# A change to a kernel

A Trainium2 kernel in raw Bass. Each change is traced through the code before it is run; then its result is given, and at the end why.

## The inputs

From the reference program:

~~~python
kernel_name = 'mk_flamingo_gated_d2_seqx_r8_ea9c28'
~~~

The reference program's inputs, by name, type and shape:

~~~text
x: float32 [4, 256, 256]
ctx_1024: float32 [4, 256, 128]
g_xattn: float32 [2]
g_ffn: float32 [2]
L0_xattn_in_proj_w: float32 [256, 128]
L0_xattn_conv_w: float32 [256, 4]
L0_xattn_conv_b: float32 [256]
L0_xattn_x_proj_w: float32 [40, 256]
L0_xattn_dt_proj_w: float32 [256, 8]
L0_xattn_dt_proj_b: float32 [256]
L0_xattn_A_log: float32 [256, 16]
L0_xattn_D: float32 [256]
L0_ffn_gate_w: float32 [14, 256]
L0_ffn_cls_w: float32 [14, 256]
L0_ffn_extra_scale: float32 [14]
L0_ffn_extra_bias: float32 [14]
L0_ffn_wg: float32 [14, 176, 256]
L0_ffn_wu: float32 [14, 176, 256]
L0_ffn_wd: float32 [14, 256, 176]
L0_ffn_sg: float32 [352, 256]
L0_ffn_su: float32 [352, 256]
L0_ffn_sd: float32 [256, 352]
L1_xattn_in_proj_w: float32 [256, 128]
L1_xattn_conv_w: float32 [256, 1, 4]
L1_xattn_conv_b: float32 [256]
L1_xattn_x_proj_w: float32 [40, 256]
L1_xattn_dt_proj_w: float32 [256, 8]
L1_xattn_dt_proj_b: float32 [256]
L1_xattn_A_log: float32 [256, 16]
L1_xattn_D: float32 [256]
L1_ffn_router_w: float32 [16, 256]
L1_ffn_router_bias: float32 [16]
L1_ffn_Wu: float32 [16, 256, 128]
L1_ffn_Wg: float32 [16, 256, 128]
L1_ffn_Wd: float32 [16, 128, 256]
L1_ffn_Su: float32 [1, 256, 256]
L1_ffn_Sg: float32 [1, 256, 256]
L1_ffn_Sd: float32 [1, 256, 256]
~~~

## The kernel

This version passes the check below. Parts that the changes do not touch are left out, as marked.

~~~python
from contextlib import ExitStack
import concourse.bass as bass
from concourse import mybir
import numpy as np
F32 = mybir.dt.float32
BF16 = mybir.dt.bfloat16
F32R = mybir.dt.float32r
U32 = mybir.dt.uint32
ALU = mybir.AluOpType
ACT = mybir.ActivationFunctionType
AX_X = mybir.AxisListType.X
P = 128
NB = 4
UNITS = 2 * NB
L = 256
D = 256
DCTX = 128
NH = D // P
NS = 16
DR = 8
TAPS = 4
NQ = NS // 2
GRP = 32
EXPERTS = (14, 16)
INTER = (176, 128)
SHARED = (352, 256)
PIECE = 256
HIDDEN = tuple(EXPERTS[y] * INTER[y] + SHARED[y] for y in range(2))
NP = tuple(HIDDEN[y] // PIECE for y in range(2))
WIDE = NH * 2 * PIECE
BLOCKS = 4
BT = 2 * L
EPS = 1e-5
SMALL = 16 * 6
GU_BANKS = 3
CONSTS = 5
ROUTER_STEPS = 16
SP_STEPS = 4
AFTER_SOFTPLUS = 6
LAST = {"S": 13, "first": 2 * NP[0] + 1, "L0": 2 * NP[0] + 1, "L1": 2 * NP[1] + 1, "L1 last": 2 * NP[1] + 1,
        "M": 2 * NP[1] + 1}
def scans(now, ahead):
    return [(half, 0, NQ - len(now) + i) for i, half in enumerate(now)] + [
        (half, 1, i) for i, half in enumerate(ahead)]
SCAN = {"S": scans(range(NQ), []), "first": scans([0, 2, 4, 6, 8, 10, 12, 13], [17, 19, 20]),
        "L0": scans([0, 2, 5, 7, 10], [15, 17, 20]), "L1": scans([0, 2, 4, 6, 8], [12, 14, 16]),
        "L1 last": scans([0, 2, 4, 6, 8], []), "M": []}
AHEAD = 3
FETCH = {kind: [(max(half - 1, 0), ahead, q) for half, ahead, q in SCAN[kind]
                if ahead or q != AHEAD or kind in ("S", "first")] +
               [(LAST[kind], 1, AHEAD) for half, ahead, q in SCAN[kind] if (ahead, q) == (1, 0)] for kind in SCAN}
BREP = {kind: [(max(half - (kind not in ['S']), 0), ahead, q) for half, ahead, q in FETCH[kind]] for kind in SCAN}
B_BY_VECTOR = {"S": [(0, q) for q in range(NQ)], "first": [(0, 0), (0, 1), (0, 2), (0, 6), (0, 7)], "L0": [],
               "L1": [], "L1 last": [], "M": []}
WEIGH = {kind: [(half + (kind != "S"), ahead, q) for half, ahead, q in SCAN[kind]] for kind in SCAN}
LAG = {'S': 1, 'first': 3, 'L0': 3, 'L1': 3, 'L1 last': 3, 'M': 0}
SUM = {kind: [(half + LAG[kind], ahead, q) for half, ahead, q in SCAN[kind]] for kind in SCAN}
GATE = {kind: max([half for half, ahead, q in SUM[kind] if not ahead] + [0]) for kind in SCAN}
TO_TURN = {'S': 1, 'first': 2, 'L0': 2, 'L1': 2, 'L1 last': 2, 'M': 0}
TURN_Y = {kind: GATE[kind] + TO_TURN[kind] for kind in SCAN}
TURN_X = {kind: TURN_Y[kind] + 2 for kind in SCAN}
LOGITS = {kind: TURN_X[kind] + 1 for kind in SCAN}
ROUTE = {kind: LOGITS[kind] + (kind != "S") for kind in SCAN}
BEGIN = {kind: GATE[kind] - 1 if (SCAN[kind] and SCAN[kind][-1][1]) else None for kind in SCAN}
PARTS = {"S": TURN_X["S"], "first": 2 * NP[0] - 1, "L0": 2 * NP[0] - 1, "L1": 2 * NP[1] - 1,
         "L1 last": 2 * NP[1] - 1, "M": None}
PREP = {0: [("conv", 1, 1)], 1: [("conv", 2, 0)], 2: [("proj", 1, 0)], 3: [("conv", 2, 1), ("dt", 1, 0)],
        4: [("conv", 3, 0)], 5: [("proj", 2, 0)], 6: [("conv", 3, 1), ("dt", 2, 0)], 8: [("proj", 3, 0)],
        9: [("dt", 3, 0)]}
EXP_AT, LN_AT = (0, 10), (1, 2)
SOFTPLUS_OUT = {(1, 3 + 2 * (g - 1) + i): [(g, (2 * i, 2 * i + 1))] for g in (1, 2, 3) for i in (0, 1)}
SPLIT_0 = {4: [(0, 0)], 7: [(0, 1)], 11: [(0, 2)]}
SPLIT_1 = {0: [(0, 3)], 2: [(0, 4)], 4: [(0, 5)], 10: [(0, 6)], 11: [(0, 7)], 13: [(0, 8)],
           15: [(0, 9)], 17: [(0, 10)]}
PK, at = {}, 0
for _name, _n in (("conv_b", NH), ("dt_b", NH), ("D", NH), ("A_log", NH * NS), ("xp", NH * P),
                  ("w_in", D), ("w_dt", D)):
    PK[_name] = (at, at + _n)
    at += _n
PKCOLS = at
RW = (2 * EXPERTS[0], EXPERTS[1])
def pieces_before(m, y):
    return NP[0] * m if y == 0 else NP[1] * m + NB * (NP[0] - NP[1])
def segments(y, j):
    out, f = [], j * PIECE
    while f < (j + 1) * PIECE:
        e = min(f // INTER[y], EXPERTS[y])
        end = (j + 1) * PIECE if e == EXPERTS[y] else min((e + 1) * INTER[y], (j + 1) * PIECE)
        out.append((f - j * PIECE, end - j * PIECE, e))
        f = end
    return out
def wait(eng, sem, value):
    if not isinstance(value, int) or value > 0:
        eng.wait_ge(sem, value)
def build(nc, x_in, ctx_in, pack_in, convw_in, gates_in, wide_in, down_in, router_in, rows_in, const_in,
          sel_in, out):
    with ExitStack() as stack:
        def sb(name, shape, dt=F32, on=stack):
            return on.enter_context(nc.sbuf_tensor(name, shape, dt))
        def ps(name, shape):
            return stack.enter_context(nc.psum_tensor(name, shape, F32))
        def sem(name):
            return stack.enter_context(nc.semaphore(name))
        x = sb("x", [P, NB, NH, D])
        down_w = sb("down_w", [P, NP[0], 2 * D])
        ident = sb("ident", [P, P])
        iota = sb("iota", [P, NS])
        sel = sb("sel", [P, 2 * NS], BF16)
        router_w = [sb(f"router_w{y}", [P, NH, RW[y]]) for y in range(2)]
        rows = sb("rows", [P, 2 * EXPERTS[0] + EXPERTS[1]])
        gates = sb("gates", [P, 4])
        gate_f = sb("gate_f", [P, 4])
        a_neg = sb("a_neg", [P, UNITS, NH, NS])
        d_col = sb("d_col", [P, UNITS, NH])
        minus_half = sb("minus_half", [P, NH])
        ones = sb("ones", [P, 1])
        eps = sb("eps", [P, NH])
        pause = sb("pause", [P, 1])
        u = sb("u", [P, NH, UNITS, L])
        delta = sb("delta", [P, NH, UNITS, L])
        bstack = sb("bstack", [P, UNITS, L], BF16)
        du = sb("du", [P, NH, L])
        a_now = sb("a_now", [P, NH, NS])
        decay = sb("decay", [P, 2, NH * 2 * L])
        state = sb("state", [P, 2, NH * 2 * L])
        b_now = sb("b_now", [P, 2, 2, L])
        c_now = sb("c_now", [P, 2, 2, L])
        acc = sb("acc", [P, NH, L])
        stat = [sb(f"{n}_stat", [P, NH, 6]) for n in "zx"]
        mv = [sb(f"{n}_mv", [P, NH, 2]) for n in "zx"]
        rstd = [sb(f"{n}_rstd", [P, NH]) for n in "zx"]
        normed = sb("normed", [P, NH, D])
        z_silu = sb("z_silu", [P, NH, L])
        xn_next = sb("xn_next", [P, NH, L])
        xn_hi = sb("xn_hi", [P, NH, L], F32R)
        xn_lo = sb("xn_lo", [P, NH, L], F32R)
        cw = [sb(f"cw{y}", [P, NH, EXPERTS[y] + 1]) for y in range(2)]
        cw_next = sb("cw_next", [P, NH, max(EXPERTS)])
        lg = sb("lg", [P, NH, 32])
        r_a = sb("r_a", [P, NH, NS])
        r_b = sb("r_b", [P, NH, NS])
        r_e = sb("r_e", [P, NH, NS])
        r_one = sb("r_one", [P, NH])
        r_sum = sb("r_sum", [P, NH])
        top = sb("top", [P, NH, 8])
        top_i = sb("top_i", [P, NH, 8], U32)
        top_f = sb("top_f", [P, NH, 8])
        mask = sb("mask", [P, NH, NS])
        th = sb("th", [P, NH, PIECE])
        hid = sb("hid", [P, 2, NH, PIECE])
        hid_t = sb("hid_t", [P, 2, NH, P])
        with ExitStack() as early:
            sb("place0", [P, 2 * WIDE], on=early)
            convw = [sb(f"convw{y}", [P, TAPS, D], on=early) for y in range(2)]
            w_taps = [sb(f"w_taps{y}", [P, TAPS, D], on=early) for y in range(2)]
            v_th = sb("v_th", [P, NH, BT], on=early)
            v_half = sb("v_half", [P, NH, BT], on=early)
            ctx_t = sb("ctx_t", [P, NB, L + TAPS - 1], on=early)
            pack = [sb(f"pack{y}", [P, PKCOLS], on=early) for y in range(2)]
            half_b = sb("half_b", [P, 2, NH], on=early)
            xdbl = sb("xdbl", [P, BT], on=early)
            rest = sb("rest", [P, BT], on=early)
            mid = sb("mid", [P, BT], BF16, on=early)
            sb("to_place6", [P, 4 * WIDE - NB * (L + TAPS - 1) - 2 * PKCOLS - 2 * NH - 5 * BT // 2], on=early)
            sp_q = sb("sp_q", [P, NH * BT], on=early)
            sp_w = sb("sp_w", [P, BLOCKS, NH * BT], on=early)
            sp_ln = sb("sp_ln", [P, BLOCKS, NH * BT], on=early)
        with ExitStack() as same_place:
            wide_raw = sb("wide_raw", [P, NP[0], 2, WIDE], on=same_place)
        wide_hl = sb("wide_hl", [P, NP[0], 2, WIDE], F32R)
        ps_gu = ps("ps_gu", [P, GU_BANKS, 512])
        ps_t = ps("ps_t", [P, 512])
        ps_out = ps("ps_out", [P, 512])
        ps_b = ps("ps_b", [P, 512])
        ps_c = ps("ps_c", [P, 512])
        ps_x = ps("ps_x", [P, 512])
        small_in = sem("small_in")
        rest_in = sem("rest_in")
        convw_in_s = [sem(f"convw_in{y}") for y in range(2)]
        x_loaded = sem("x_loaded")
        pack_in_s = [sem(f"pack_in{y}") for y in range(2)]
        ctx_in_s = [sem(f"ctx_in{i}") for i in range(2)]
        raw_in = [sem(f"raw_in{j}") for j in range(NP[0])]
        down_in_s = [sem(f"down_in{j}") for j in range(NP[0])]
        stored = sem("stored")
        const_set = sem("const_set")
        edge_set = sem("edge_set")
        gate_tanh = sem("gate_tanh")
        gate_ready = sem("gate_ready")
        a_exp = sem("a_exp")
        a_ready = sem("a_ready")
        half_b_ready = sem("half_b_ready")
        taps_ready = sem("taps_ready")
        conv_psum = sem("conv_psum")
        conv_read = sem("conv_read")
        u_ready = sem("u_ready")
        xdbl_psum = sem("xdbl_psum")
        xdbl_ready = sem("xdbl_ready")
        split_step = sem("split_step")
        dt_psum = sem("dt_psum")
        dt_read = sem("dt_read")
        exp_done = sem("exp_done")
        ln_done = sem("ln_done")
        softplus_step = sem("softplus_step")
        a_now_ready = sem("a_now_ready")
        du_ready = sem("du_ready")
        acc_init = sem("acc_init")
        brep_psum = sem("brep_psum")
        b_copied = sem("b_copied")
        crep_psum = sem("crep_psum")
        c_copied = sem("c_copied")
        weighted = sem("weighted")
        dbu_done = sem("dbu_done")
        decay_ready = sem("decay_ready")
        scan_done = sem("scan_done")
        acc_first = sem("acc_first")
        acc_done = sem("acc_done")
        stat_done = [sem(f"{n}_stat_done") for n in "zx"]
        mv_done = [sem(f"{n}_mv_done") for n in "zx"]
        eps_done = [sem(f"{n}_eps_done") for n in "zx"]
        rstd_done = [sem(f"{n}_rstd_done") for n in "zx"]
        normed_done = [sem(f"{n}_normed_done") for n in "zx"]
        z_tanh = sem("z_tanh")
        z_silu_done = sem("z_silu_done")
        gated_done = sem("gated_done")
        y_psum = sem("y_psum")
        x_gated = sem("x_gated")
        xn_psum = sem("xn_psum")
        xn_next_ready = sem("xn_next_ready")
        xn_hi_ready = sem("xn_hi_ready")
        xn_lo_ready = sem("xn_lo_ready")
        wide_hi_done = sem("wide_hi_done")
        wide_lo_done = sem("wide_lo_done")
        logits_psum = sem("logits_psum")
        logits_done = sem("logits_done")
        router_tanh = sem("router_tanh")
        router_exp_in = sem("router_exp_in")
        router_exp = sem("router_exp")
        router_step = sem("router_step")
        cw_ready = sem("cw_ready")
        gu_psum = sem("gu_psum")
        tanh_done = sem("tanh_done")
        silu_done = sem("silu_done")
        hid_done = sem("hid_done")
        hid_psum = sem("hid_psum")
        hid_t_ready = sem("hid_t_ready")
        down_done = sem("down_done")
        x_added = sem("x_added")
        def pk(y, name):
            a, b = PK[name]
            return pack[y][:, a:b]
        def flat(a):
            return a.rearrange("p b l -> p (b l)")
        def of_block(a, g):
            return a[:, :, 2 * g:2 * g + 2]
        def split_at(k, half):
            at = {0: SPLIT_0, 1: SPLIT_1, NB: {2 * j + 5: [(1, j)] for j in range(NP[1])}}
            return at[k].get(half, []) if k in at else []
        def blocks_for(k):
            return 1 if isinstance(k, int) and k < 2 else BLOCKS
        def nth_split(y, j):
            return NP[0] * y + j
        block = stack.enter_context(nc.Block())
        def times_b(eng, s, q):
# ... lines 265 to 267 left out
            else:
                eng.wait_ge(b_copied, NQ * (s - 1) + q + 1)
                b = b_now[:, q % 2]
            if q == 0:
                eng.wait_ge(du_ready, s + 1)
            wait(eng, acc_done, NQ * s + q - 1)
            eng.tensor_tensor(
                state[:, q % 2].rearrange("p (h i l) -> p h i l", h=NH, i=2),
                du[:].unsqueeze(2).broadcast_to([P, NH, 2, L]),
                b.unsqueeze(1).broadcast_to([P, NH, 2, L]), ALU.mult).then_inc(dbu_done, 1)
        def b_bank(s, q):
            return ps_gu[:, 2] if isinstance(s, int) and s == 0 and q % 2 else ps_b[:]
        def stages(eng, stage):
            stage(0, "S", None, 0)
            stage(1, "first", 0, 0)
            with eng.Fori(2, NB) as k:
                stage(k, "L0", 0, 0)
            stage(NB, "L0", 0, 1)
            with eng.Fori(NB + 1, 2 * NB - 1) as k:
                stage(k, "L1", 1, 1)
            stage(2 * NB - 1, "L1 last", 1, 1)
            stage(2 * NB, "M", 1, None)
        def events(table, kind, half):
            return [(ahead, q) for at, ahead, q in table[kind] if at == half]
        @block.sync
        def _(sp):
            def of_block_pair(y):
                sp.dma_start(pack[y][:], pack_in[y]).then_inc(pack_in_s[y], 16)
                sp.dma_start(convw[y][:], convw_in[y:y + 1, :].broadcast_to([P, TAPS * D]).rearrange(
                    "p (k e) -> p k e", k=TAPS)).then_inc(convw_in_s[y], 16)
                sp.dma_start(ctx_t[:, 2 * y:2 * y + 2], ctx_in[:, 2 * y:2 * y + 2]).then_inc(ctx_in_s[y], 16)
# ... lines 299 to 308 left out
            def raw(y, j):
                sp.dma_start(wide_raw[:, j, 1], wide_in[y][j]).then_inc(raw_in[j], 16)
# ... lines 311 to 326 left out
            def down_again(j):
                sp.wait_ge(down_done, pieces_before(NB - 1, 0) + j + 1)
                sp.dma_start(down_w[:, j], down_in[1][j]).then_inc(down_in_s[j], 16)
# ... lines 330 to 339 left out
        def split_b(eng, g):
            bs = bstack[:, 2 * g:2 * g + 2].rearrange("p b l -> p (b l)")
            n = 4 * g
            eng.wait_ge(xdbl_ready, 2 * g + 2)
            eng.tensor_tensor(rest[:], xdbl[:], bs, ALU.subtract).then_inc(split_step, 1)
            eng.wait_ge(split_step, n + 1)
            eng.tensor_copy(mid[:], rest[:]).then_inc(split_step, 1)
            eng.wait_ge(split_step, n + 2)
            eng.tensor_copy(bs[2 * GRP:3 * GRP], mid[2 * GRP:3 * GRP]).then_inc(split_step, 1)
            eng.wait_ge(split_step, n + 3)
            eng.tensor_tensor(bs[3 * GRP:4 * GRP], rest[3 * GRP:4 * GRP], mid[3 * GRP:4 * GRP],
                              ALU.subtract).then_inc(split_step, 1)
# ... lines 352 to 371 left out
        def _(pool):
# ... lines 373 to 378 left out
            def times_c(s, q):
                pool.wait_ge(scan_done, NQ * s + q + 1)
                pool.wait_ge(c_copied, NQ * s + q + 1)
                pair = state[:, q % 2].rearrange("p (h i l) -> p h i l", h=NH, i=2)
                nc.gpsimd.tensor_tensor(pair, pair, c_now[:, q % 2].unsqueeze(1).broadcast_to([P, NH, 2, L]),
                                        ALU.mult).then_inc(weighted, 1)
            def inverse_std(i, k):
                pool.wait_ge(mv_done[i], NH * (k + 1))
                nc.gpsimd.tensor_tensor(rstd[i][:], mv[i][:, :, 1], eps[:], ALU.add).then_inc(eps_done[i], 1)
                pool.wait_ge(eps_done[i], k + 1)
                nc.gpsimd.tensor_tensor(rstd[i][:], rstd[i][:], minus_half[:], ALU.pow).then_inc(rstd_done[i], 1)
            def stage(k, kind, my, sy):
                for half in range(LAST[kind] + 1):
                    for ahead, q in events(FETCH, kind, half):
                        if (ahead, q) not in B_BY_VECTOR[kind]:
                            times_b(nc.gpsimd, k + ahead, q)
                    for ahead, q in events(WEIGH, kind, half):
# ... lines 396 to 414 left out
        def _(act):
# ... lines 416 to 428 left out
            def conv_out(g, h):
                act.wait_ge(conv_psum, 2 * g + h + 1)
                if g:
                    act.wait_ge(u_ready, 2 * (g - 1) + h + 1)
                b = half_b[:, g // 2, h:h + 1]
                nc.scalar.activation(v_th[:, h], ps_gu[:, h], ACT.Tanh, bias=b, scale=0.5)
                nc.scalar.activation(v_half[:, h], ps_gu[:, h], ACT.Identity, bias=b,
                                     scale=0.5).then_inc(conv_read, 1)
            def proj_out(g):
                act.wait_ge(xdbl_psum, g + 1)
                if g:
                    act.wait_ge(dt_psum, 2 * g)
                    act.wait_ge(split_step, 4 * g)
                nc.scalar.activation(xdbl[:], ps_out[:], ACT.Identity).then_inc(xdbl_ready, 1)
                nc.scalar.activation(bstack[:, 2 * g:2 * g + 2].rearrange("p b l -> p (b l)"),
                                     ps_out[:], ACT.Identity).then_inc(xdbl_ready, 1)
            def dt_out(g):
                y = g // 2
                for h in range(NH):
                    bank = ps_out if h else ps_t
                    act.wait_ge(dt_psum, 2 * g + h + 1)
                    b = pk(y, "dt_b")[:, h:h + 1]
                    nc.scalar.activation(flat(of_block(delta, g)[:, h]), bank[:], ACT.Relu, bias=b)
                    nc.scalar.activation(sp_w[:, g, h * BT:(h + 1) * BT], bank[:], ACT.Abs,
                                         bias=b).then_inc(dt_read, 1)
            def softplus_exp(g0, g1):
                w = sp_w[:, g0:g1].rearrange("p g f -> p (g f)")
                act.wait_ge(dt_read, 2 * g1)
                nc.scalar.activation(w, w, ACT.Exp, scale=-1.0).then_inc(exp_done, 1)
            def softplus_ln(g0, g1):
                act.wait_ge(exp_done, 1 + (g0 > 0))
                act.wait_ge(const_set, CONSTS)
                nc.scalar.activation(sp_ln[:, g0:g1].rearrange("p g f -> p (g f)"),
                                     sp_w[:, g0:g1].rearrange("p g f -> p (g f)"), ACT.Ln,
                                     bias=ones[:, 0:1]).then_inc(ln_done, 1)
# ... lines 464 to 470 left out
            def decays(s, q):
                wait(act, scan_done, NQ * s + q - 1)
                if q == 0:
                    act.wait_ge(softplus_step, SP_STEPS * blocks_for(s))
# ... lines 475 to 484 left out
            def copy_b(s, q):
                act.wait_ge(brep_psum, NQ * s + q + 1)
                wait(act, dbu_done, NQ * s + q - 1)
                nc.scalar.activation(b_now[:, q % 2].rearrange("p i l -> p (i l)"), ps_b[:],
                                     ACT.Identity).then_inc(b_copied, 1)
            def copy_c(s, q):
                act.wait_ge(crep_psum, NQ * s + q + 1)
                wait(act, weighted, NQ * s + q - 1)
                nc.scalar.activation(c_now[:, q % 2].rearrange("p i l -> p (i l)"), ps_c[:],
                                     ACT.Identity).then_inc(c_copied, 1)
            def first_sum(s):
                act.wait_ge(u_ready, 2 * blocks_for(s))
                wait(act, y_psum, s)
                for h in range(NH):
                    nc.scalar.activation(acc[:, h], u[:, h, s], ACT.Identity,
                                         scale=d_col[:, s, h:h + 1]).then_inc(acc_init, 1)
# ... lines 501 to 505 left out
                def tanh(j, t):
                    act.wait_ge(gu_psum, 2 * (base + j) + t + 1)
                    wait(act, hid_done, 2 * base + (2 * (j - 1) + t + 1 if j else 0))
                    nc.scalar.activation(th[:, t], ps_gu[:, (2 * j + t) % GU_BANKS, 0:PIECE], ACT.Tanh,
                                         scale=0.5).then_inc(tanh_done, 1)
                def turn(j):
                    act.wait_ge(hid_psum, base + j + 1)
                    wait(act, down_done, base + j)
                    nc.scalar.activation(hid_t[:].rearrange("p k t n -> p (k t n)"), ps_t[:],
                                         ACT.Identity).then_inc(hid_t_ready, 1)
# ... lines 516 to 572 left out
        def _(pe):
            def conv(g, h):
                y, b0 = g // 2, 2 * (g % 2)
                pe.wait_ge(taps_ready, y + 1)
                pe.wait_ge(ctx_in_s[g % 2], 16)
                if g:
                    pe.wait_ge(conv_read, 2 * (g - 1) + h + 1)
                for k in range(TAPS):
                    mm = pe.matmul(ps_gu[:, h], w_taps[y][:, k, h * P:(h + 1) * P],
                                   ctx_t[:, b0:b0 + 2, k:k + L], start=(k == 0), stop=(k == TAPS - 1))
                mm.then_inc(conv_psum, 1)
            def proj(g):
                y = g // 2
                pe.wait_ge(u_ready, 2 * g + 2)
                pe.wait_ge(pack_in_s[y], 16)
                if g:
                    pe.wait_ge(dt_read, 2 * g)
                for h in range(NH):
                    mm = pe.matmul(ps_out[:], pk(y, "xp")[:, h * P:(h + 1) * P],
                                   flat(of_block(u, g)[:, h]), start=(h == 0), stop=(h == 1))
                mm.then_inc(xdbl_psum, 1)
            def dt(g):
                pe.wait_ge(xdbl_ready, 2 * g + 2)
                for h in range(NH):
                    pe.matmul((ps_out if h else ps_t)[:], pk(g // 2, "w_dt")[0:GRP, h * P:(h + 1) * P], xdbl[0:GRP],
                              start=True, stop=True).then_inc(dt_psum, 1)
# ... lines 599 to 604 left out
            def brep(s, q):
# ... lines 606 to 608 left out
                elif q == 0 and isinstance(s, int) and s == 1:
                    pe.wait_ge(dbu_done, NQ)
                else:
                    wait(pe, b_copied, NQ * (s - 1) + q)
                for i in range(2):
                    mm = pe.matmul(b_bank(s, q)[:, i * L:(i + 1) * L],
# ... lines 615 to 617 left out
            def crep(s, q):
                pe.wait_ge(split_step, 4 * blocks_for(s))
                wait(pe, c_copied, NQ * s + q)
                for i in range(2):
                    n = NS + 2 * q + i
                    mm = pe.matmul(ps_c[:, i * L:(i + 1) * L], sel[:, n:n + 1].broadcast_to([P, P]),
                                   bstack[:, s, :], start=True, stop=True)
                mm.then_inc(crep_psum, 1)
            def turn4(bank, src, done):
                for t in range(NH):
                    for h in range(NH):
                        mm = pe.transpose(bank[:, t * D + h * P:t * D + (h + 1) * P],
                                          src[:, h, t * P:(t + 1) * P], ident[:])
                mm.then_inc(done, 1)
            def stage(k, kind, my, sy):
# ... lines 633 to 636 left out
                def gate_up(j, t):
# ... lines 638 to 641 left out
                    elif isinstance(k, int) and k == 1 and 2 * j + t == 2:
                        pe.wait_ge(dbu_done, NQ)
                    elif 2 * j + t >= GU_BANKS:
                        pe.wait_ge(hid_done, 2 * (base + j) + t + 1 - GU_BANKS)
# ... lines 646 to 653 left out
                def turn(j):
                    pe.wait_ge(hid_done, 2 * (base + j) + 2)
                    wait(pe, hid_t_ready, base + j)
                    for blk in range(2):
                        for t in range(NH):
                            o = (blk * 2 + t) * P
                            mm = pe.transpose(ps_t[:, o:o + P], hid[:, j % 2, t, blk * P:(blk + 1) * P], ident[:])
                    mm.then_inc(hid_psum, 1)
                def down_product(j):
                    pe.wait_ge(hid_t_ready, base + j + 1)
                    pe.wait_ge(down_in_s[j], 16 * (my + 1))
                    if j == 0:
                        wait(pe, x_added, m)
                    for t in range(NH):
                        for blk in range(2):
                            mm = pe.matmul(ps_out[:, t * D:(t + 1) * D], hid_t[:, blk, t],
                                           down_w[:, j, blk * D:(blk + 1) * D],
                                           start=(j == 0 and blk == 0 and t == 0),
                                           stop=(j == np_ - 1 and blk == 1 and t == 1), skip_group_check=True)
                    mm.then_inc(down_done, 1)
                def of_s(half):
                    for ahead, q in events(BREP, kind, half):
                        brep(k + ahead, q)
                    for ahead, q in events(SCAN, kind, half):
                        crep(k + ahead, q)
                    if half == TURN_Y[kind]:
# ... lines 680 to 716 left out
        def _(dve):
            def taps(y):
                dve.wait_ge(convw_in_s[y], 16)
                dve.wait_ge(pack_in_s[y], 16)
                nc.vector.tensor_tensor(w_taps[y][:], pk(y, "w_in").unsqueeze(1).broadcast_to([P, TAPS, D]),
                                        convw[y][:], ALU.mult).then_inc(taps_ready, 1)
            def silu_conv(g, h):
                dve.wait_ge(conv_read, 2 * g + h + 1)
                nc.vector.scalar_tensor_tensor(out=flat(of_block(u, g)[:, h]), in0=v_th[:, h],
                                               scalar=1.0, in1=v_half[:, h], op0=ALU.add,
                                               op1=ALU.mult).then_inc(u_ready, 1)
# ... lines 728 to 739 left out
            def hold():
                nc.vector.memset(pause[:], 0.0)
            def stats(i, k, b):
                hold()
                for t in range(NH):
                    nc.vector.bn_stats(stat[i][:, t], x[:, b, t]).then_inc(stat_done[i], 1)
                dve.wait_ge(stat_done[i], NH * (k + 1))
                hold()
                for t in range(NH):
                    nc.vector.bn_aggr(mv[i][:, t], stat[i][:, t]).then_inc(mv_done[i], 1)
            def normalise(i, k, b):
                dve.wait_ge(mv_done[i], NH * (k + 1))
                dve.wait_ge(rstd_done[i], k + 1)
                for t in range(NH):
                    nc.vector.tensor_scalar(normed[:, t], x[:, b, t], mv[i][:, t, 0:1], rstd[i][:, t:t + 1],
                                            ALU.subtract, ALU.mult).then_inc(normed_done[i], 1)
# ... lines 756 to 759 left out
                def chain(ins):
                    step[0] += 1
                    ins.then_inc(router_step, 1)
                    dve.wait_ge(router_step, base + step[0])
                def over(a):
                    return a.unsqueeze(2).broadcast_to([P, NH, ne])
# ... lines 766 to 822 left out
            def take_weights(s, sy):
                dve.wait_ge(router_step, ROUTER_STEPS * (s + 1))
                nc.vector.tensor_copy(cw[sy][:, :, 0:EXPERTS[sy]], cw_next[:, :, 0:EXPERTS[sy]]).then_inc(cw_ready, 1)
            def begin(s):
                dve.wait_ge(softplus_step, SP_STEPS * blocks_for(s))
                dve.wait_ge(u_ready, 2 * blocks_for(s))
                wait(dve, dbu_done, NQ * s)
                nc.vector.tensor_tensor(du[:], delta[:, :, s], u[:, :, s], ALU.mult).then_inc(du_ready, 1)
                dve.wait_ge(a_ready, 1)
                wait(dve, decay_ready, NQ * s)
                nc.vector.tensor_copy(a_now[:], a_neg[:, s]).then_inc(a_now_ready, 1)
            def scan(s, q):
                dve.wait_ge(dbu_done, NQ * s + q + 1)
                dve.wait_ge(decay_ready, NQ * s + q + 1)
                nc.vector.tensor_tensor_scan(state[:, q % 2], decay[:, q % 2], state[:, q % 2], 0.0,
                                             ALU.mult, ALU.add).then_inc(scan_done, 1)
            def add_up(s, q):
                pair = state[:, q % 2].rearrange("p (h i l) -> p h i l", h=NH, i=2)
                dve.wait_ge(weighted, NQ * s + q + 1)
                if q == 0:
                    dve.wait_ge(acc_init, NH * (s + 1))
                else:
                    dve.wait_ge(acc_done, NQ * s + q)
                nc.vector.tensor_tensor(acc[:], acc[:], pair[:, :, 0], ALU.add).then_inc(acc_first, 1)
                dve.wait_ge(acc_first, NQ * s + q + 1)
                nc.vector.tensor_tensor(acc[:], acc[:], pair[:, :, 1], ALU.add).then_inc(acc_done, 1)
            def stage(k, kind, my, sy):
# ... lines 850 to 852 left out
                np_ = NP[my] if on else 0
                first = isinstance(k, int) and k == 0
                if son:
                    b = k - NB * sy
                def silu_gate(j, t):
                    dve.wait_ge(tanh_done, 2 * (base + j) + t + 1)
                    nc.vector.scalar_tensor_tensor(out=th[:, t], in0=th[:, t], scalar=1.0,
                                                   in1=ps_gu[:, (2 * j + t) % GU_BANKS, 0:PIECE], op0=ALU.add,
                                                   op1=ALU.mult).then_inc(silu_done, 1)
                def hidden(j, t):
                    dve.wait_ge(silu_done, 2 * (base + j) + t + 1)
                    if j == 0:
                        dve.wait_ge(cw_ready, m + 1)
                    wait(dve, hid_psum, base + (j - 1 if j else 0))
                    for f0, f1, e in segments(my, j):
                        ins = nc.vector.scalar_tensor_tensor(
                            out=hid[:, j % 2, t, f0:f1],
                            in0=ps_gu[:, (2 * j + t) % GU_BANKS, PIECE + f0:PIECE + f1],
                            scalar=cw[my][:, t, e:e + 1], in1=th[:, t, f0:f1], op0=ALU.mult, op1=ALU.mult)
                    ins.then_inc(hid_done, 1)
                def gate():
                    dve.wait_ge(z_silu_done, k + 1)
                    dve.wait_ge(acc_done, NQ * (k + 1))
                    nc.vector.scalar_tensor_tensor(out=acc[:], in0=acc[:], scalar=gate_f[:, sy:sy + 1],
                                                   in1=z_silu[:], op0=ALU.mult, op1=ALU.mult).then_inc(gated_done, 1)
                def update_x():
                    dve.wait_ge(y_psum, k + 1)
                    nc.vector.tensor_tensor(x[:, b].rearrange("p t e -> p (t e)"), x[:, b].rearrange("p t e -> p (t e)"),
                                            ps_x[:], ALU.add).then_inc(x_gated, 1)
                    dve.wait_ge(x_gated, k + 1)
                if kind in ("S", "first"):
                    begin(k)
                for half in range(LAST[kind] + 1):
# ... lines 886 to 888 left out
                    if son:
                        if half == 1:
# ... lines 891 to 894 left out
                            stats(0, k, b)
                    for ahead, q in events(SCAN, kind, half):
                        if first:
                            times_b(nc.vector, k + ahead, q)
                    if j < np_:
# ... lines 900 to 902 left out
                    for ahead, q in events(SUM, kind, half):
                        if not first:
                            add_up(k + ahead, q)
                    for ahead, q in events(SCAN, kind, half):
                        if (ahead, q) in B_BY_VECTOR[kind] and not first:
                            times_b(nc.vector, k + ahead, q)
                        scan(k + ahead, q)
                    if isinstance(k, int):
                        for g, steps in SOFTPLUS_OUT.get((k, half), []):
                            softplus_end(g, steps)
                    if first and half == 0:
                        taps(1)
                    if first and half == 0:
                        silu_conv(1, 0)
                    if first:
                        for what, g, h in PREP.get(half - 1, []):
                            if what == "conv":
# ... lines 920 to 926 left out
                    for ahead, q in events(SUM, kind, half):
                        if first:
                            add_up(k + ahead, q)
                    if half == GATE[kind]:
# ... lines 931 to 955 left out
def kernel(**inp):
# ... lines 957 to 962 left out
    def halves(a):
        return a.reshape(NH, P, -1).transpose(1, 0, 2)
    def packed(y):
        g = lambda n: v[f"L{y}_xattn_{n}"]
        proj = g("x_proj_w").T
        w_dt = np.concatenate([g("dt_proj_w").T, zeros((P - DR, D), np.float32)], 0)
        parts = [halves(g("conv_b")[:, None]), halves(g("dt_proj_b")[:, None]), halves(g("D")[:, None]),
                 halves(g("A_log")), halves(np.concatenate([proj[:, :DR], zeros((D, GRP - DR), np.float32)] + [proj[:, DR:]] * 3, 1)),
                 g("in_proj_w").T, w_dt]
        return np.ascontiguousarray(np.concatenate([p.reshape(P, -1) for p in parts], 1))
    def expert_weights(gate, up, down):
        n = gate.shape[1] // PIECE
        w = np.stack([gate, up], 1).reshape(NH, P, 2, n, PIECE).transpose(3, 1, 0, 2, 4).reshape(n, P, -1)
        d = down.reshape(n, 2, P, D).transpose(0, 2, 1, 3).reshape(n, P, -1)
        return w, d
# ... lines 978 to 990 left out
    const = np.concatenate([np.eye(P, dtype=np.float32), np.tile(np.arange(NS, dtype=np.float32), (P, 1))], 1)
# ... lines 992 to 1003 left out
    aps = {n: nc.dram_tensor(n, a.shape, _mybir.dt.from_np(a.dtype), kind="ExternalInput").ap()
           for n, a in arrays.items()}
    out = nc.dram_tensor("out", (NB, P, NH, D), _mybir.dt.float32, kind="ExternalOutput").ap()
# ... lines 1007 to 1013 left out
~~~

## The check

Each version is built for the chip and then run in the instruction-level simulator with its race detector on. The run must end, and the outputs must be finite and agree with the reference within bounds. A version can fail by a data race, a semaphore race, a deadlock, NaN or inf, wrong values, a read of memory that it has not written, or a refusal by the build. The simulator fills memory that was never written with NaN and refuses most reads of bytes that still belong to an earlier tile.

## Change 1, to the kernel above

~~~diff
--- before.py
+++ after.py
@@ -42,8 +42,8 @@
 def scans(now, ahead):
     return [(half, 0, NQ - len(now) + i) for i, half in enumerate(now)] + [
         (half, 1, i) for i, half in enumerate(ahead)]
-SCAN = {"S": scans(range(NQ), []), "first": scans([0, 2, 4, 6, 8, 10, 12, 13], [17, 19, 20]),
-        "L0": scans([0, 2, 5, 7, 10], [15, 17, 20]), "L1": scans([0, 2, 4, 6, 8], [12, 14, 16]),
+SCAN = {"S": scans(range(NQ), []), "first": scans([0, 2, 4, 6, 8, 10, 12, 14], [17, 19, 21]),
+        "L0": scans([0, 3, 6, 9, 11], [15, 18, 21]), "L1": scans([0, 2, 4, 6, 8], [12, 15, 17]),
         "L1 last": scans([0, 2, 4, 6, 8], []), "M": []}
 AHEAD = 3
 FETCH = {kind: [(max(half - 1, 0), ahead, q) for half, ahead, q in SCAN[kind]
@@ -53,7 +53,7 @@
 B_BY_VECTOR = {"S": [(0, q) for q in range(NQ)], "first": [(0, 0), (0, 1), (0, 2), (0, 6), (0, 7)], "L0": [],
                "L1": [], "L1 last": [], "M": []}
 WEIGH = {kind: [(half + (kind != "S"), ahead, q) for half, ahead, q in SCAN[kind]] for kind in SCAN}
-LAG = {'S': 1, 'first': 3, 'L0': 3, 'L1': 3, 'L1 last': 3, 'M': 0}
+LAG = {'S': 1, 'first': 2, 'L0': 2, 'L1': 2, 'L1 last': 2, 'M': 0}
 SUM = {kind: [(half + LAG[kind], ahead, q) for half, ahead, q in SCAN[kind]] for kind in SCAN}
 GATE = {kind: max([half for half, ahead, q in SUM[kind] if not ahead] + [0]) for kind in SCAN}
 TO_TURN = {'S': 1, 'first': 2, 'L0': 2, 'L1': 2, 'L1 last': 2, 'M': 0}
~~~

### Trace

1. Hunks.
 - SCAN: "first" moves q7 from 13 to 14, and the last ahead scan from 20 to 21. L0 becomes 0,3,6,9,11 with ahead 15,18,21. L1's ahead scans become 12,15,17.
 - LAG: 3 becomes 2 for first, L0, L1 and L1 last.
 - Through the derived tables FETCH, BREP, WEIGH, SUM, GATE, TURN_*, LOGITS, ROUTE and BEGIN, these touch `state[:, q % 2]`, `b_now`, `c_now`, `decay`, `acc`, banks `ps_b`/`ps_c`, and the counts `dbu_done`, `scan_done`, `weighted`, `acc_done`, `b_copied`. Shapes do not change.

2. Does every event still fall inside its stage? NP = (2816/256, 2304/256) = (11, 9), so LAST is 23 for first/L0 and 19 for L1. Ahead sums land at 19,21,23 (first), 17,20,23 (L0) and 14,17,19 (L1). WEIGH ends at 22, 22, 18. Nothing is dropped.

3. GATE: first 14+2 = 16, L0 11+2 = 13, both as before. L1 and L1 last go from 11 to 10, so TURN_Y = 12, TURN_X = 14, LOGITS = 15, ROUTE = 16, all below 19. BEGIN is 15, 12, 9, each after that stage's last own scan (14, 11, 8). The begin call site is left out.

4. Can the two state slots deadlock? `wait(eng, acc_done, NQ * s + q - 1)` makes product q need sum q-2.
 - L0: q5 is fetched at 5 and needs sum q3 at 2; ahead q0, fetched at 14, needs sum q6 at 11; ahead q2, fetched at 20, needs ahead sum q0 at 17.
 - L1: ahead q1, fetched at 14, needs sum q7 at 10; q2, fetched at 16, needs ahead sum q0 at 14.
 - The q3 fetched at LAST needs ahead sum q1: 21 against 23 in first, 20 against 23 in L0, 17 against 19 in L1.
 - The next stage's q4 needs ahead sum q2, at 23 or 19 of the previous stage. Every needed sum sits earlier on the vector queue, so no cycle shows.

5. `acc` reuse: ahead sum q0 comes at 19, 17, 14, after TURN_Y at 18, 15, 12. `add_up` waits `acc_init, NH * (s + 1)`, and `first_sum` waits `y_psum, s`; those waits order the overwrite. The ACT call position is left out.

6. `dbu_done` has two producers in "first": B_BY_VECTOR gives q 0,1,2,6,7 to the vector engine, Pool makes 3,4,5. Both use `.then_inc(dbu_done, 1)`, and `scan` waits only for the count `NQ * s + q + 1`. Is q2 (vector) still finished before q3 (Pool) may increment?

7. Take s = 1. Vector's loop runs `if not first: add_up(...)` before the loop holding `times_b(nc.vector, ...)` and `scan`. Half 4 holds scan q2.
 - Before: sum q1 was at 2+3 = 5, so the vector queue read times_b q2, scan q2 (waiting 11), then add_up q1.
 - After: sum q1 is at 2+2 = 4, so the queue reads add_up q1, times_b q2, scan q2.

8. Pool's q3 product is fetched at half 5. Its printed waits are `b_copied` >= 4 and `acc_done` >= 8+3-1 = 10. Count 10 is met by add_up q1, formerly behind scan q2 and now ahead of q2's product. Pool's preceding work on the state slots is WEIGH q1 at half 3 (needs scan q1); WEIGH q2 at half 5 follows FETCH in the loop.

9. Could `b_copied` hold Pool back? `copy_b(1,3)` waits `dbu_done` >= 8+3-1 = 10, met by products q0 and q1. It also needs brep q3, whose printed general wait is b_copied 8*0+3 = 3, the copy of q2's B; that copy is no completion of q2's product. A line of brep is left out, but the printed waits contain nothing on product q2.

10. So once `acc_done` = 10, vector product q2 into `state[:, 0]` and Pool product q3 into `state[:, 1]` run unordered. With `dbu_done` at 10, either one can make it 11. Scan q2's wait for 11 may be met by Pool's increment while q2's product is unfinished. Queue order does not rescue it: the Trainium skill's VectorE page says the pipeline drain does not make a same-engine read-after-write safe without a semaphore.

11. Other handovers: q5 (Pool) to q6 (vector at 12) is guarded by scan q5 at half 10 on the vector queue. Vector q7 to ahead q0 is guarded by begin's `wait(dve, dbu_done, NQ * s)` and `du_ready`. q3 to q4 both run on Pool. Only q2/q3 opens.

12. Ranking: no cycle, dropped event or shape fault appears. The q2/q3 pair leaves a wait on `dbu_done` that two unordered increments can satisfy, on every schedule as an ordering fact; the stale read of `state[:, 0]` is its consequence. The forecast is a semaphore race in stage "first", half 4.

Verdict before the run: it fails with a semaphore race (chance of passing: 8 in 100).

### Result

The version failed with a semaphore race.

~~~text
SemaphoreRace: Pool (I-230) increments semaphore 159:dbu_done from 11 to 12 and is not ordered after DVE (I-5123)'s wait for it >= 11, which can be met by DVE (I-5121) (incremented it to 11) and also by this update: on hardware the wait may pass after either.
~~~

## Trying a fix

Steps 6 to 10 already found it. The message's Pool increment from 11 to 12 is product q3 of s = 1; its DVE update to 11 is product q2, and the wait for 11 is scan q2's. A repair can place Pool's increment after the vector engine's, which `times_b` can do itself.

~~~diff
--- before.py
+++ after.py
@@ -272,4 +272,6 @@
                 eng.wait_ge(du_ready, s + 1)
             wait(eng, acc_done, NQ * s + q - 1)
+            if isinstance(s, int) and s == 1:
+                eng.wait_ge(dbu_done, NQ + q)
             eng.tensor_tensor(
                 state[:, q % 2].rearrange("p (h i l) -> p h i l", h=NH, i=2),
~~~

For s = 1 each product now follows the previous increment, so Pool's 11 to 12 comes after the update that scan q2 counted. The vector queue reaches product q2 after sum q1, whose weighting Pool does at half 3, before fetching q3 at half 5; no cycle follows. Product q6 needs count 14, already guaranteed by scan q5. The schedule and lag stay. The remaining risk is a fault hidden behind this one, likely around left-out call positions. Chance of passing: 85 in 100.

The patched version passed the check.

The run confirms that the added wait closes the reported race and that the check finds nothing hidden behind it; the patched version was not run on a chip. It cures the fault with the whole change kept. Pool's q3 product gives up its overlap with the vector engine's q2 product. By steps 10 and 11 only q = 3 needed the wait; the other products of s = 1 get it too, and no run tested it without them.

## Why change 1 failed

For a wait for at least a count, an increment that it did not count is safe when ordered after the wait, or after the increments that the wait counted. The message names only the first way; the patch uses the second.

With LAG 3, sum q1 came at half 5, behind scan q2 on the vector queue, so the first way held.

A chip could be harmed: by the VectorE page, scan q2 could read an unfinished `state[:, 0]`.

The trace in hindsight. The forecast was right. Steps 7 to 10 decided it, and they hold: step 7 found the moved sum, and step 8 found that this sum releases Pool.

The result settles step 9's doubt: the lines left out of brep (606 to 608 and 615 to 617, where step 9 speaks of one line) supply no ordering that saves the wait. Steps 3 and 5 lean on the left-out begin and `first_sum` call sites, and say so. Step 11's reading, that only q2/q3 opens, fits the one pair reported, but the patched version does not test it alone, since its wait covers every product of s = 1.

To carry over. When a schedule change moves a step whose semaphore releases another engine, look at each wait on a counter that both engines increment, where the wait does not count the released increment. If the moved step no longer follows such a wait, and nothing else orders the other engine's increment after it, then where, as here, every increment is 1 and only this wait tells its engine of the counted ones, that increment must be ordered after the increments which the wait counts, or it can meet the wait in their place.
